# Graph neural network layer with gated edge messages and segment sums

A Trainium2 kernel in raw Bass, and a series of changes to it. Each change is traced through the code, then its result is given.

`setup` loads the weights and the edge lists and turns each destination into a `slot`, its offset from the base of a 128-node window. `node_prelude` normalizes the node rows, writes a gather table to DRAM and puts transposed rows into `aggT`. `edge_path` runs 403 units of 512 edges: Scalar and Vector split operands into high and low float32r parts, Tensor runs the two edge layers, GpSimd gathers table rows, and `segment` multiplies one-hot rows in `oh` with the messages to sum them into a PSUM window. Every fourth unit closes a window, which is transposed and added into `aggT`; `general_path` is a second route through DRAM, and `epilogue` applies the output layers. Within each block the engines have their own queues, and counting semaphores order every shared buffer, most of them two halves deep.

## The inputs

The reference program's inputs, by name, type and shape:

~~~text
x: float32 [6250, 256]
src: int32 [206250]
dst: int32 [206250]
edge_attr_65: float32 [206250, 65]
L0_gnn_W_e1: float32 [256, 64]
L0_gnn_b_e1: float32 [256]
L0_gnn_W_e2: float32 [256, 256]
L0_gnn_b_e2: float32 [256]
L0_gnn_W_le: float32 [256, 256]
L0_gnn_b_le: float32 [256]
L0_gnn_W_g1: float32 [256, 256]
L0_gnn_b_g1: float32 [256]
L0_gnn_ln_g: float32 [256]
L0_gnn_ln_b: float32 [256]
L0_gnn_W_g2: float32 [256, 256]
L0_gnn_b_g2: float32 [256]
~~~

## The kernel

This version passes the check below. Parts that the changes do not touch are left out, as marked.

~~~python
import concourse.bass as bass
from concourse import mybir
from contextlib import ExitStack
F32 = mybir.dt.float32
F32R = mybir.dt.float32r
I32 = mybir.dt.int32
ALU = mybir.AluOpType
ACT = mybir.ActivationFunctionType
AX = mybir.AxisListType
N = 6250
E = 206250
D = 256
F = 64
EPS = 1e-05
P = 128
NT = 49
NP = NT * P
LAST = N - (NT - 1) * P
ST = 125
NS = E // ST
TILES = (E + P - 1) // P
FULL = E // P
TAIL = E - FULL * P
UNITS = TILES // 4
GU = 4
GROUPS = (UNITS + GU - 1) // GU
GE = GU * 4 * P
TOP = NP - P
NR = 3
NX = 4
NODE_GROUPS = [(4 * g, min(4, NT - 4 * g)) for g in range((NT + 3) // 4)]
X_CHUNKS = [(7 * c, 7) for c in range(6)] + [(42, 6)]
def gnn(nc, x, src, dst, src_m, dst_m, pol_m, pol, first, attrT, W_e1T, b_e1, b_e1r, W_e2, b_e2, W_leT, b_le,
        W_g1T, b_g1, ln_g, ln_b, W_g2T, b_g2, out):
    ctx = ExitStack()
    with ctx:
        tables = nc.dram_tensor("gather_table", [NP, D], F32, kind="Internal").ap()
        aggd = nc.dram_tensor("aggregate_table", [NP + P, D], F32, kind="Internal").ap()
        def sb(name, shape, dt=F32, c=ctx):
            return c.enter_context(nc.sbuf_tensor(name, shape, dt))
        def sem(name, c=ctx):
            return c.enter_context(nc.semaphore(name))
        bank = [ctx.enter_context(nc.psum_tensor(f"bank{i}", [P, 512], F32)) for i in range(8)]
        ident = sb("ident", [P, P])
        ones = sb("ones", [P, P])
        iota_i = sb("iota_i", [P, P], I32)
        iota = sb("iota", [P, P])
        aggT = sb("aggT", [P, 2, NP])
        w1 = sb("w1", [P, D])
# ... lines 50 to 54 left out
        onr = sb("onr", [P, P], F32R)
        sidx = sb("sidx", [P, TILES], I32)
        slot = sb("slot", [P, TILES])
        gt = sb("gt", [P, TILES])
        base = sb("base", [P, GROUPS])
        base_i = sb("base_i", [1, GROUPS], I32)
        flag_i = sb("flag_i", [1, 1], I32)
        b1 = sb("b1", [P, 2])
        we2 = sb("we2", [P, 2, D])
        be2 = sb("be2", [P, 2])
        wle = sb("wle", [P, 2, D])
        wc = sb("wc", [P, 2, D])
        c2 = sb("c2", [1, D])
        ble = sb("ble", [P, D])
        wg1 = sb("wg1", [P, 2, D])
        bg1 = sb("bg1", [1, D])
        lng = sb("lng", [P, 2])
        lnb = sb("lnb", [P, 2])
        wg2 = sb("wg2", [P, 2, D])
        bg2 = sb("bg2", [P, D])
        st = sb("st", [P, NT, 6])
        mv = sb("mv", [P, NT, 2])
        rs = sb("rs", [P, NT])
        def setup():
            with ExitStack() as c:
                dst_i = sb("dst_i", [P, TILES], I32, c)
                first_i = sb("first_i", [P, GROUPS], I32, c)
                low2 = sb("low2", [P, 4], F32, c)
                bad = sb("bad", [P, 1], F32, c)
                s_w = sem("s_w", c)
                s_i = sem("s_i", c)
                s_m = sem("s_m", c)
                s_io = sem("s_io", c)
                s_z = sem("s_zp", c)
                s_c = sem("s_c", c)
                s_v = sem("s_v", c)
                s_bad = sem("s_bad", c)
                s_f = sem("s_f", c)
                block = c.enter_context(nc.Block())
                loads = [
                    (w1[0:F, :], W_e1T), (w1[F:P, :], W_e1T),
                    (btmp[64:65, :], b_e1r[None, :]), (btmp[96:97, :], b_e1r[None, :]),
                    (b1[:, :], b_e1),
                    (we2[:, :, :], W_e2.rearrange("(k p) n -> p k n", p=P)),
                    (be2[:, :], b_e2),
                    (wle[:, :, :], W_leT.rearrange("(k p) n -> p k n", p=P)),
                    (ble[:, :], b_le[None, :].broadcast_to([P, D])),
                    (wg1[:, :, :], W_g1T.rearrange("(k p) n -> p k n", p=P)),
                    (bg1[:, :], b_g1[None, :]),
                    (lng[:, :], ln_g),
                    (lnb[:, :], ln_b),
                    (wg2[:, :, :], W_g2T.rearrange("(k p) n -> p k n", p=P)),
                    (bg2[:, :], b_g2[None, :].broadcast_to([P, D])),
                ]
                edges = [
                    (dst_i[:, 0:FULL], dst_m), (dst_i[0:TAIL, FULL:TILES], dst[FULL * P:E][:, None]),
                    (sidx[:, 0:FULL], src_m), (sidx[0:TAIL, FULL:TILES], src[FULL * P:E][:, None]),
                    (gt[:, 0:FULL], pol_m), (gt[0:TAIL, FULL:TILES], pol[FULL * P:E][:, None]),
                    (first_i[:, :], first[None, :].broadcast_to([P, GROUPS])),
                ]
                @block.sync
                def _(eng):
                    for dst_ap, src_ap in loads:
                        eng.dma_start(dst_ap, src_ap).then_inc(s_w, 16)
                @block.scalar
                def _(eng):
                    eng.wait_ge(s_z, 3)
                    for dst_ap, src_ap in edges:
                        eng.dma_start(dst_ap, src_ap).then_inc(s_i, 16)
                @block.gpsimd
                def _(eng):
# ... lines 126 to 132 left out
                    eng.memset(w1r[:, 1, :].bitcast(F32), 0.0).then_inc(s_m, 1)
                    eng.iota(iota_i[:, :], pattern=[[1, P]], base=0, channel_multiplier=0).then_inc(s_io, 1)
                    eng.wait_ge(s_m, 1)
                    eng.affine_select(out=ident[:, :], in_=ident[:, :], compare_op=ALU.not_equal, fill=1.0,
                                      base=0, pattern=[[-1, P]], channel_multiplier=1)
                @block.tensor
                def _(eng):
# ... lines 140 to 149 left out
                    eng.wait_ge(s_m, 2)
                    eng.matmul(bank[2][0:1, 0:1], bad[:, 0:1], ones[:, 0:1], start=True, stop=True).then_inc(s_f, 1)
                @block.vector
                def _(eng):
                    n = [0]
                    def link(ins):
                        n[0] += 1
                        ins.then_inc(s_v, 1)
                        eng.wait_ge(s_v, n[0])
                    eng.wait_ge(s_io, 1)
                    eng.tensor_copy(iota[:, :], iota_i[:, :])
                    eng.memset(low2[:, :], 0.0)
                    eng.wait_ge(s_i, 16 * len(edges))
                    eng.tensor_copy(base[:, :], first_i[:, :])
                    eng.tensor_copy(slot[:, :], dst_i[:, :])
                    link(eng.tensor_scalar(gt[:, :], gt[:, :], 0.0, 1.0, ALU.max, ALU.min))
                    link(eng.tensor_scalar(gt[:, :], gt[:, :], 0.01, None, ALU.add))
                    link(eng.tensor_scalar(base[:, :], base[:, :], float(TOP), None, ALU.min))
                    eng.tensor_copy(base_i[:, :], base[0:1, :])
                    w = 4 * GU
                    m = FULL // w
                    sv = slot[:, 0:m * w].rearrange("p (g k) -> p g k", k=w)
                    bv = base[:, 0:m].rearrange("p (g k) -> p g k", k=1).broadcast_to([P, m, w])
                    eng.tensor_tensor(sv, sv, bv, ALU.subtract)
                    link(eng.tensor_scalar(slot[:, m * w:TILES], slot[:, m * w:TILES], base[:, m:m + 1], None, ALU.subtract))
                    eng.tensor_reduce(low2[:, 0:1], slot[:, 0:FULL], axis=AX.X, op=ALU.max)
                    eng.tensor_reduce(low2[:, 1:2], slot[:, 0:FULL], axis=AX.X, op=ALU.min)
                    eng.tensor_copy(low2[0:TAIL, 2:3], slot[0:TAIL, FULL:TILES])
                    link(eng.tensor_copy(low2[0:TAIL, 3:4], slot[0:TAIL, FULL:TILES]))
                    link(eng.tensor_scalar(low2[:, 0:4:2], low2[:, 0:4:2], float(P - 1), None, ALU.is_gt))
                    link(eng.tensor_scalar(low2[:, 1:4:2], low2[:, 1:4:2], 0.0, None, ALU.is_lt))
                    eng.tensor_reduce(bad[:, 0:1], low2[:, :], axis=AX.X, op=ALU.max).then_inc(s_bad, 1)
                    eng.tensor_scalar(slot[:, :], slot[:, :], -1.0, None, ALU.mult)
                    eng.wait_ge(s_c, 1)
                    eng.wait_ge(s_m, 2)
                    link(eng.tensor_copy(wc[:, :, :], bank[0][:, :].rearrange("p (k n) -> p k n", k=2)))
                    link(eng.tensor_copy(c2[:, :], bank[1][0:1, 0:D]))
                    eng.tensor_copy(c2r[0:1, :], c2[:, :])
                    eng.tensor_copy(wcr[:, 0, :, :], wc[:, :, :])
                    eng.tensor_copy(w1r[:, 0, :], w1[:, :])
                    link(eng.tensor_copy(btmr[64:65, :], btmp[64:65, :]))
                    link(eng.tensor_copy(btmr[96:97, :], btmp[96:97, :]))
                    eng.tensor_tensor(c2r[32:33, :], c2[:, :], c2r[0:1, :].bitcast(F32), ALU.subtract)
                    eng.tensor_tensor(wcr[:, 1, :, :], wc[:, :, :], wcr[:, 0, :, :].bitcast(F32), ALU.subtract)
                    eng.tensor_tensor(w1r[0:F, 1, :], w1[0:F, :], w1r[0:F, 0, :].bitcast(F32), ALU.subtract)
                    eng.tensor_copy(w1r[64:65, 1, :], btmp[64:65, :])
                    eng.tensor_tensor(w1r[96:97, 1, :], btmp[96:97, :], btmr[96:97, :].bitcast(F32), ALU.subtract)
                    eng.wait_ge(s_f, 1)
                    eng.tensor_copy(flag_i[:, :], bank[2][0:1, 0:1])
        def node_prelude(tag):
            with ExitStack() as c:
                x_sb = sb(f"x_sb{tag}", [P, NT, D], F32, c)
                xn = sb(f"xn{tag}", [P, 2, 4, D], F32, c)
                h = sb(f"h{tag}", [P, 2, 4, D], F32, c)
                hb = sb(f"hb{tag}", [P, 2, 4, D], F32, c)
                s_z = sem(f"s_z{tag}", c)
                s_x = [sem(f"s_x{tag}_{i}", c) for i in range(len(X_CHUNKS) + 1)]
                s_st = sem(f"s_st{tag}", c)
                s_ag = sem(f"s_ag{tag}", c)
                s_sq = sem(f"s_sq{tag}", c)
                s_rs = sem(f"s_rs{tag}", c)
# ... lines 211 to 218 left out
                def _(eng):
                    for i, (t, n) in enumerate(X_CHUNKS):
                        eng.dma_start(x_sb[:, t:t + n, :],
                                      x[t * P:(t + n) * P, :].rearrange("(t p) d -> p t d", p=P)).then_inc(s_x[i], 16)
                    eng.wait_ge(s_z, 1)
                    eng.dma_start(x_sb[0:LAST, NT - 1, :], x[(NT - 1) * P:N, :]).then_inc(s_x[-1], 16)
                    for g, (t, n) in enumerate(NODE_GROUPS):
                        eng.wait_ge(s_hb, g + 1)
                        eng.dma_start(tables[t * P:(t + n) * P, :].rearrange("(t p) d -> p t d", p=P),
                                      hb[:, g % 2, 0:n, :]).then_inc(s_o[g % 2], 16)
                    for i in range(2):
                        eng.wait_ge(s_o[i], 16 * len(range(i, len(NODE_GROUPS), 2)))
                @block.vector
                def _(eng):
# ... lines 233 to 242 left out
                    eng.wait_ge(s_ag, 1)
                    eng.tensor_scalar(rs[:, :], mv[:, :, 1], EPS, None, ALU.add).then_inc(s_ag, 1)
                    eng.wait_ge(s_sq, 1)
                    eng.reciprocal(rs[:, :], rs[:, :]).then_inc(s_rs, 1)
                    eng.wait_ge(s_rs, 1)
                    for g, (t, n) in enumerate(NODE_GROUPS):
                        if g >= 2:
                            eng.wait_ge(s_h, g - 1)
                        for k in range(n):
                            last = eng.tensor_scalar(xn[:, g % 2, k, :], x_sb[:, t + k, :], mv[:, t + k, 0:1],
                                                     rs[:, t + k:t + k + 1], ALU.subtract, ALU.mult)
                        last.then_inc(s_n, 1)
                def evacuate(eng, g):
                    t, n = NODE_GROUPS[g]
                    eng.wait_ge(s_t, g + 1)
                    for k in range(2):
                        last = eng.copy(aggT[:, k, t * P:(t + n) * P], bank[2 * (g % 2) + k][:, 0:n * P])
                    last.then_inc(s_e, 1)
                @block.scalar
                def _(eng):
                    eng.wait_ge(s_ag, 2)
                    eng.activation(rs[:, :], rs[:, :], ACT.Sqrt).then_inc(s_sq, 1)
                    for g, (t, n) in enumerate(NODE_GROUPS):
                        eng.wait_ge(s_n, g + 1)
                        if g >= 2:
                            eng.wait_ge(s_hb, g - 1)
                            eng.wait_ge(s_t, g - 1)
                        eng.activation(h[:, g % 2, 0:n, :], xn[:, g % 2, 0:n, :], ACT.Relu).then_inc(s_h, 1)
                        if g >= 1:
                            evacuate(eng, g - 1)
                    evacuate(eng, len(NODE_GROUPS) - 1)
                @block.gpsimd
                def _(eng):
                    for g, (t, n) in enumerate(NODE_GROUPS):
                        eng.wait_ge(s_h, g + 1)
                        if g >= 2:
                            eng.wait_ge(s_o[g % 2], 16 * (g // 2))
                        for k in range(n):
                            last = eng.tensor_tensor(hb[:, g % 2, k, :], h[:, g % 2, k, :], ble[:, :], ALU.add)
                        last.then_inc(s_hb, 1)
                @block.tensor
                def _(eng):
                    for g, (t, n) in enumerate(NODE_GROUPS):
                        eng.wait_ge(s_h, g + 1)
                        if g >= 2:
                            eng.wait_ge(s_e, g - 1)
                        for j in range(n):
                            for k in range(2):
                                last = eng.transpose(bank[2 * (g % 2) + k][:, j * P:j * P + P],
                                                     h[:, g % 2, j, k * P:k * P + P], ident[:, :])
                        last.then_inc(s_t, 1)
        def edge_path():
            with ExitStack() as c:
                raw = sb("raw", [F, NR, 1024], F32, c)
                m1 = sb("m1", [P, 2, 512], F32R, c)
                m2 = sb("m2", [P, 2, 512], F32R, c)
                hh = sb("hh", [P, 2, 2, 512], F32R, c)
                hl = sb("hl", [P, 2, 2, 512], F32R, c)
                hx = sb("hx", [P, NX, 4, D], F32, c)
                mh = sb("mh", [P, 2, 4, D], F32R, c)
                ml = sb("ml", [P, 2, 4, D], F32R, c)
                oh = sb("oh", [P, 2, 4, P], F32R, c)
                away = sb("away", [P, 2, 4, P], F32, c)
                agw = sb("agw", [P, 2, D], F32, c)
                r_load = [sem(f"r_load{i}", c) for i in range(NR)]
                r_hx = [sem(f"r_hx{i}", c) for i in range(NX)]
                r_m2 = sem("r_m2", c)
                r_rh = sem("r_rh", c)
                r_rl = sem("r_rl", c)
                r_l1 = sem("r_l1", c)
                r_hh = sem("r_hh", c)
                r_hl = sem("r_hl", c)
                r_l2 = sem("r_l2", c)
                r_t = sem("r_t", c)
                r_mh = sem("r_mh", c)
                r_ml = sem("r_ml", c)
                r_oh = sem("r_oh", c)
                r_aw = sem("r_aw", c)
                r_sg = sem("r_sg", c)
                r_ev = sem("r_ev", c)
                r_tr = sem("r_tr", c)
                r_ad = sem("r_ad", c)
                LA = [bank[0], bank[1]]
                LB = [bank[2], bank[3], bank[4], bank[5]]
                SG = [bank[6], bank[7]]
                block = c.enter_context(nc.Block())
                @block.sync
                def _(eng):
                    for n in range((UNITS + 1) // 2):
                        if n >= NR:
                            eng.wait_ge(r_rh, 2 * (n - NR) + 2)
                            eng.wait_ge(r_rl, 2 * (n - NR) + 2)
                        w = min(1024, E - 1024 * n)
                        eng.dma_start(raw[:, n % NR, 0:w], attrT[1:1 + F, 1024 * n:1024 * n + w]).then_inc(r_load[n % NR], 16)
                @block.gpsimd
                def _(eng):
                    for u in range(UNITS):
                        if u >= NX:
                            eng.wait_ge(r_t, 2 * (u - NX) + 2)
                        for j in range(4):
                            t = 4 * u + j
                            eng.indirect_dma_start(out=hx[:, u % NX, j, :], out_offset=None, in_=tables,
                                                   in_offset=bass.IndirectOffsetOnAxis(ap=sidx[:, t:t + 1], axis=0)
                                                   ).then_inc(r_hx[u % NX], 16)
                def part(u):
                    return raw[:, (u // 2) % NR, 512 * (u % 2):512 * (u % 2) + 512]
                def loaded(eng, u):
                    eng.wait_ge(r_load[(u // 2) % NR], 16 * ((u // 2) // NR + 1))
                @block.scalar
                def _(eng):
                    def raw_high(u):
                        loaded(eng, u)
                        if u >= 2:
                            eng.wait_ge(r_l1, 2 * (u - 2) + 2)
                        eng.copy(m1[0:F, u % 2, :], part(u))
                        eng.copy(m2[0:F, u % 2, :], part(u)).then_inc(r_rh, 1)
                    def hidden_high(u):
                        if u >= 2:
                            eng.wait_ge(r_l2, 2 * (u - 2) + 2)
                        for k in range(2):
                            eng.wait_ge(r_l1, 2 * u + k + 1)
                            eng.activation(hh[:, u % 2, k, :], LA[k][:, :], ACT.Relu).then_inc(r_hh, 1)
                    def message_high(u):
                        if u >= 2:
                            eng.wait_ge(r_sg, u - 1)
                        for q in range(2):
                            eng.wait_ge(r_t, 2 * u + q + 1)
                            eng.activation(mh[:, u % 2, 2 * q:2 * q + 2, :],
                                           LB[(2 * u + q) % 4][:, :].rearrange("p (j n) -> p j n", j=2),
                                           ACT.Relu).then_inc(r_mh, 1)
                    def onehot(u):
                        if u >= 2:
                            eng.wait_ge(r_oh, u - 1)
                        for j in range(4):
                            t = 4 * u + j
                            last = eng.activation(away[:, u % 2, j, :], iota[:, :], ACT.Abs, bias=slot[:, t:t + 1])
                        last.then_inc(r_aw, 1)
                    def onehot_end(u):
                        eng.wait_ge(r_aw, u + 1)
                        if u >= 2:
                            eng.wait_ge(r_sg, u - 1)
                        eng.activation(oh[:, u % 2, :, :], away[:, u % 2, :, :], ACT.Relu, bias=1.0,
                                       scale=-1.0).then_inc(r_oh, 1)
                    def window_out(g):
                        eng.wait_ge(r_sg, min(GU * g + GU, UNITS))
                        if g >= 2:
                            eng.wait_ge(r_tr, g - 1)
                        eng.copy(agw[:, g % 2, :], SG[g % 2][:, 0:D]).then_inc(r_ev, 1)
                    raw_high(0)
                    raw_high(1)
                    hidden_high(0)
                    for u in range(UNITS):
                        if u + 1 < UNITS:
                            hidden_high(u + 1)
                        if u + 2 < UNITS:
                            raw_high(u + 2)
                        onehot(u)
                        message_high(u)
                        onehot_end(u)
                        if u % GU == 0 and u >= GU:
                            window_out(u // GU - 1)
                    window_out(GROUPS - 1)
                @block.vector
                def _(eng):
                    def raw_low(u):
                        loaded(eng, u)
                        eng.wait_ge(r_rh, u + 1)
                        eng.tensor_tensor(m1[F:P, u % 2, :], part(u), m1[0:F, u % 2, :].bitcast(F32),
                                          ALU.subtract).then_inc(r_rl, 1)
                    def hidden_low(u):
                        if u >= 2:
                            eng.wait_ge(r_l2, 2 * (u - 2) + 2)
                        for k in range(2):
                            eng.wait_ge(r_hh, 2 * u + k + 1)
                            eng.scalar_tensor_tensor(out=hl[:, u % 2, k, :], in0=LA[k][:, :], scalar=0.0,
                                                     in1=hh[:, u % 2, k, :].bitcast(F32),
                                                     op0=ALU.max, op1=ALU.subtract).then_inc(r_hl, 1)
                    def total(u):
                        eng.wait_ge(r_hx[u % NX], 64 * (u // NX + 1))
                        for q in range(2):
                            eng.wait_ge(r_l2, 2 * u + q + 1)
                            for j in range(2):
                                t = 4 * u + 2 * q + j
                                b = LB[(2 * u + q) % 4][:, D * j:D * j + D]
                                last = eng.scalar_tensor_tensor(out=b, in0=b, scalar=gt[:, t:t + 1],
                                                                in1=hx[:, u % NX, 2 * q + j, :],
                                                                op0=ALU.mult, op1=ALU.add)
                            last.then_inc(r_t, 1)
                    def message_low(u):
                        if u >= 2:
                            eng.wait_ge(r_sg, u - 1)
                        for q in range(2):
                            eng.wait_ge(r_mh, 2 * u + q + 1)
                            eng.scalar_tensor_tensor(out=ml[:, u % 2, 2 * q:2 * q + 2, :].rearrange("p j n -> p (j n)"),
                                                     in0=LB[(2 * u + q) % 4][:, :], scalar=0.0,
                                                     in1=mh[:, u % 2, 2 * q:2 * q + 2, :].rearrange("p j n -> p (j n)").bitcast(F32),
                                                     op0=ALU.max, op1=ALU.subtract).then_inc(r_ml, 1)
                    def window_add(g):
                        b0 = eng.value_load(base_i[0:1, g:g + 1], min_val=0, max_val=TOP)
                        eng.wait_ge(r_tr, g + 1)
                        if g >= 1:
                            eng.wait_ge(r_ad, g)
                        to = aggT[:, :, bass.ds(b0, P)]
                        eng.tensor_tensor(to, to, SG[g % 2][:, 0:2 * P].rearrange("p (k n) -> p k n", k=2),
                                          ALU.add).then_inc(r_ad, 1)
                    eng.memset(m2[64:P, :, :].bitcast(F32), 0.0).then_inc(r_m2, 1)
                    eng.wait_ge(r_m2, 1)
                    eng.memset(m2[64:65, :, :].bitcast(F32), 1.0)
                    eng.memset(m2[96:97, :, :].bitcast(F32), 1.0).then_inc(r_m2, 1)
                    raw_low(0)
                    raw_low(1)
                    hidden_low(0)
                    for u in range(UNITS):
                        if u + 1 < UNITS:
                            hidden_low(u + 1)
                        if u + 2 < UNITS:
                            raw_low(u + 2)
                        total(u)
                        message_low(u)
                        if u % GU == 2 and u >= GU:
                            window_add(u // GU - 1)
                    if (UNITS - 1) % GU < 2:
                        window_add(GROUPS - 2)
                    window_add(GROUPS - 1)
                @block.tensor
                def _(eng):
                    def first_layer(u):
                        eng.wait_ge(r_rl, u + 1)
                        if u == 0:
                            eng.wait_ge(r_m2, 2)
                        for k in range(2):
                            if u >= 1:
                                eng.wait_ge(r_hl, 2 * (u - 1) + k + 1)
                            eng.matmul(LA[k][:, :], w1r[:, 0, k * P:k * P + P], m1[:, u % 2, :], start=True, stop=False)
                            eng.matmul(LA[k][:, :], w1r[:, 1, k * P:k * P + P], m2[:, u % 2, :],
                                       start=False, stop=True).then_inc(r_l1, 1)
                    def second_layer(u):
                        eng.wait_ge(r_hh, 2 * u + 2)
                        eng.wait_ge(r_hl, 2 * u + 2)
                        for q in range(2):
                            if u >= 2:
                                eng.wait_ge(r_ml, 2 * (u - 2) + q + 1)
                            for j in range(2):
                                o = LB[(2 * u + q) % 4][:, D * j:D * j + D]
                                e0 = (2 * q + j) * P
                                eng.matmul(o, onr[:, :], c2r[:, :], start=True, stop=False)
# ... lines 489 to 494 left out
                    def segment(u):
                        g = u // GU
                        eng.wait_ge(r_ml, 2 * u + 2)
                        eng.wait_ge(r_oh, u + 1)
                        if u % GU == 0 and g >= 2:
                            eng.wait_ge(r_ad, g - 1)
                        ends = u % GU == GU - 1 or u == UNITS - 1
                        for j in range(4):
                            o = SG[g % 2][:, 0:D]
                            eng.matmul(o, oh[:, u % 2, j, :], mh[:, u % 2, j, :], start=(u % GU == 0 and j == 0), stop=False)
                            last = eng.matmul(o, oh[:, u % 2, j, :], ml[:, u % 2, j, :], start=False, stop=(ends and j == 3))
                        last.then_inc(r_sg, 1)
                    def window_turn(g):
                        eng.wait_ge(r_ev, g + 1)
                        for k in range(2):
                            last = eng.transpose(SG[g % 2][:, k * P:k * P + P], agw[:, g % 2, k * P:k * P + P], ident[:, :])
                        last.then_inc(r_tr, 1)
# ... lines 512 to 524 left out
        def general_path(tag):
            with ExitStack() as c:
# ... lines 527 to 554 left out
                with nc.Block() as block:
                    @block.vector
                    def _(eng):
                        eng.memset(zz[:, :, :], 0.0).then_inc(s0, 1)
                        eng.wait_ge(s2, 1)
                        eng.tensor_copy(tr[:, :], tr_i[:, :])
                    @block.gpsimd
                    def _(eng):
                        eng.memset(low[:, :], 1.0).then_inc(s1, 1)
                        eng.iota(tr_i[:, :], pattern=[[0, 1]], base=NP, channel_multiplier=1).then_inc(s2, 1)
                        eng.wait_ge(s1, 1)
                        eng.affine_select(out=low[:, :], in_=low[:, :], compare_op=ALU.is_gt, fill=0.0,
                                          base=0, pattern=[[-1, P]], channel_multiplier=1)
                    @block.sync
                    def _(eng):
                        eng.wait_ge(s0, 1)
                        for t in range(0, NT + 1, 2):
                            eng.dma_start(aggd[t * P:(t + 2) * P, :].rearrange("(t p) d -> p t d", p=P),
                                          zz[:, :, :]).then_inc(s3, 16)
                        eng.wait_ge(s3, 16 * len(range(0, NT + 1, 2)))
# ... lines 575 to 585 left out
                with nc.Fori(0, NS) as i:
                    with nc.Block() as block:
                        @block.sync
                        def _(eng):
                            for s in every:
                                eng.sem_clear(s)
                        @block.gpsimd
                        def _(eng):
                            eng.dma_reset(range(sg.num, sg.num + 1))
                            eng.dma_reset(range(s_sc.num, s_sc.num + 1))
                            eng.sem_clear(sg)
                            eng.sem_clear(s_sc)
                    with nc.Block() as block:
                        @block.sync
                        def _(eng):
                            e0 = i * ST
                            eng.dma_start(raw[:, :], attrT[1:1 + F, bass.ds(e0, ST)]).then_inc(sl, 16)
                            eng.dma_start(pl[:, :], pol[bass.ds(e0, ST)][:, None]).then_inc(sl, 16)
                            eng.dma_start(si[:, :], src[bass.ds(e0, ST)][:, None]).then_inc(sl, 16)
                            eng.dma_start(di[:, :], dst[bass.ds(e0, ST)][:, None]).then_inc(sl, 16)
                            eng.dma_start(dbi[:, :], dst[bass.ds(e0, ST)][None, :].broadcast_to([ST, ST])).then_inc(sl, 16)
                        @block.gpsimd
                        def _(eng):
                            eng.wait_ge(sl, 80)
                            eng.indirect_dma_start(out=hx[:, :], out_offset=None, in_=tables,
                                                   in_offset=bass.IndirectOffsetOnAxis(ap=si[:, 0:1], axis=0)).then_inc(sg, 16)
                            eng.wait_ge(s_ss, 1)
                            eng.indirect_dma_start(out=aggd,
                                                   out_offset=bass.IndirectOffsetOnAxis(ap=ti[:, 0:1], axis=0),
                                                   in_=ssum[:, :], in_offset=None, compute_op=ALU.add).then_inc(s_sc, 16)
                            eng.wait_ge(s_sc, 16)
                        @block.tensor
                        def _(eng):
                            eng.wait_ge(sl, 80)
                            for k in range(2):
                                last = eng.matmul(bank[k][:, 0:ST], w1[0:F, k * P:k * P + P], raw[:, :], start=True, stop=True)
                            last.then_inc(s_l1, 1)
                            eng.wait_ge(s_hid, 1)
                            for k in range(2):
                                eng.matmul(bank[2][0:ST, 0:D], hid[:, k, :], wc[:, k, :], start=(k == 0), stop=False)
                            eng.matmul(bank[2][0:ST, 0:D], ones[0:1, 0:ST], c2[:, :], start=False, stop=True).then_inc(s_l2, 1)
                            eng.wait_ge(s_ms, 1)
                            eng.matmul(bank[3][0:ST, 0:D], eq[:, :], msr[:, :], start=True, stop=True).then_inc(s_sum, 1)
                        @block.scalar
                        def _(eng):
                            eng.wait_ge(s_l1, 1)
                            for k in range(2):
                                last = eng.activation(hid[:, k, :], bank[k][:, 0:ST], ACT.Relu, bias=b1[:, k:k + 1])
                            last.then_inc(s_hid, 1)
                        @block.vector
                        def _(eng):
                            n = [0]
                            def link(ins):
                                n[0] += 1
                                ins.then_inc(s_v, 1)
                                eng.wait_ge(s_v, n[0])
                            eng.wait_ge(sl, 80)
                            link(eng.tensor_scalar(gate[:, :], pl[:, :], 0.0, 1.0, ALU.max, ALU.min))
                            link(eng.tensor_scalar(gate[:, :], gate[:, :], 0.01, None, ALU.add))
                            link(eng.tensor_copy(df[:, :], di[:, :]))
                            link(eng.tensor_copy(dbf[:, :], dbi[:, :]))
                            link(eng.tensor_scalar(eq[:, :], dbf[:, :], df[:, 0:1], None, ALU.is_equal))
                            link(eng.tensor_tensor(lm[:, :], eq[:, :], low[0:ST, 0:ST], ALU.mult))
                            link(eng.tensor_reduce(cnt[:, :], lm[:, :], axis=AX.X, op=ALU.max))
                            link(eng.tensor_tensor(dl[:, :], tr[0:ST, :], df[:, :], ALU.subtract))
                            link(eng.tensor_tensor(dup[:, :], dl[:, :], cnt[:, :], ALU.mult))
                            link(eng.tensor_tensor(tf[:, :], dup[:, :], df[:, :], ALU.add))
                            link(eng.tensor_copy(ti[:, :], tf[:, :]))
                            eng.wait_ge(s_l2, 1)
                            eng.wait_ge(sg, 16)
                            link(eng.scalar_tensor_tensor(out=msg[:, :], in0=bank[2][0:ST, 0:D], scalar=gate[:, 0:1],
                                                          in1=hx[:, :], op0=ALU.mult, op1=ALU.add))
                            eng.tensor_scalar(msr[:, :], msg[:, :], 0.0, None, ALU.max).then_inc(s_ms, 1)
                            eng.wait_ge(s_sum, 1)
                            eng.tensor_copy(ssum[:, :], bank[3][0:ST, 0:D]).then_inc(s_ss, 1)
# ... lines 661 to 666 left out
                    def _(eng):
                        for t in range(NT):
                            if t >= 2:
                                eng.wait_ge(s_at, t - 1)
                            eng.dma_start(ag[:, t % 2, :], aggd[t * P:(t + 1) * P, :]).then_inc(s_al[t % 2], 16)
                    @block.tensor
                    def _(eng):
                        for t in range(NT):
                            eng.wait_ge(s_al[t % 2], 16 * (t // 2 + 1))
                            if t >= 2:
                                eng.wait_ge(s_ad, t - 1)
                            for k in range(2):
                                last = eng.transpose(bank[t % 2][:, k * P:k * P + P], ag[:, t % 2, k * P:k * P + P], ident[:, :])
                            last.then_inc(s_at, 1)
                    @block.vector
                    def _(eng):
                        for t in range(NT):
                            eng.wait_ge(s_at, t + 1)
                            to = aggT[:, :, t * P:(t + 1) * P]
                            eng.tensor_tensor(to, bank[t % 2][:, 0:2 * P].rearrange("p (k n) -> p k n", k=2), to,
                                              ALU.add).then_inc(s_ad, 1)
        def epilogue():
            with ExitStack() as c:
# ... lines 690 to 717 left out
                    def down(g):
                        t, n = NODE_GROUPS[g]
                        eng.wait_ge(s_r, g + 1)
                        for j in range(n):
                            q = t + j
                            if q >= 4:
                                eng.wait_ge(s_y, q - 3)
                            for k in range(2):
                                last = eng.matmul(bank[4 + q % 4][:, 0:D], rT[:, g % 2, k, j * P:j * P + P],
                                                  wg2[:, k, :], start=(k == 0), stop=(k == 1))
                            last.then_inc(s_g2, 1)
# ... lines 729 to 742 left out
                def _(eng):
# ... lines 744 to 750 left out
                    eng.wait_ge(s_ag, 1)
                    eng.tensor_scalar(rs[:, :], mv[:, :, 1], EPS, None, ALU.add).then_inc(s_ag, 1)
                    eng.wait_ge(s_sq, 1)
                    eng.reciprocal(rs[:, :], rs[:, :]).then_inc(s_rs, 1)
                    eng.wait_ge(s_rs, 1)
                    def finish(g):
                        t, n = NODE_GROUPS[g]
                        for j in range(n):
                            eng.wait_ge(s_xb, t + j + 1)
                            eng.wait_ge(s_g2, t + j + 1)
                            eng.tensor_tensor(x_sb[:, t + j, :], bank[4 + (t + j) % 4][:, 0:D], x_sb[:, t + j, :],
                                              ALU.add).then_inc(s_y, 1)
                    for g, (t, n) in enumerate(NODE_GROUPS):
                        for j in range(n):
                            last = eng.tensor_scalar(g1[:, t + j, :], g1[:, t + j, :], mv[:, t + j, 0:1],
                                                     rs[:, t + j:t + j + 1], ALU.subtract, ALU.mult)
                        last.then_inc(s_n, 1)
                        if g >= 2:
# ... lines 769 to 772 left out
                def _(eng):
                    eng.memset(x_sb[96:P, NT - 1, :], 0.0).then_inc(s_z, 1)
                    eng.wait_ge(s_x, 32)
                    for t in range(NT):
                        eng.tensor_tensor(x_sb[:, t, :], x_sb[:, t, :], bg2[:, :], ALU.add).then_inc(s_xb, 1)
                @block.scalar
                def _(eng):
# ... lines 780 to 784 left out
                    for g, (t, n) in enumerate(NODE_GROUPS):
# ... lines 786 to 789 left out
                        for k in range(2):
                            last = eng.activation(rT[:, g % 2, k, 0:n * P], bank[2 * (g % 2) + k][:, 0:n * P], ACT.Relu,
                                                  bias=lnb[:, k:k + 1], scale=lng[:, k:k + 1])
                        last.then_inc(s_r, 1)
                @block.sync
# ... lines 795 to 816 left out
def kernel(**inputs):
# ... lines 818 to 838 left out
    for name, a in data:
        a = _np.ascontiguousarray(a)
        arrays[f"in_{name}"] = a
        args.append(nc.dram_tensor(f"in_{name}", a.shape, _mybir.dt.from_np(a.dtype), kind="ExternalInput").ap())
    o = nc.dram_tensor("out_0", (N, D), _mybir.dt.float32, kind="ExternalOutput").ap()
# ... lines 844 to 847 left out
~~~

## The check

Each version is built for the chip and then run in the instruction-level simulator with its race detector on. The run must end, and the outputs must be finite and agree with the reference within bounds. A version can fail by a data race (a PSUM bank conflict among them), a semaphore race, a deadlock, NaN or inf, wrong values, a read of memory that it has not written, or a refusal by the build. The simulator fills memory that was never written with NaN and refuses most reads of bytes that still belong to an earlier tile.

## Change 1, to the kernel above

~~~diff
--- before.py
+++ after.py
@@ -417,6 +417,13 @@
                             eng.scalar_tensor_tensor(out=hl[:, u % 2, k, :], in0=LA[k][:, :], scalar=0.0,
                                                      in1=hh[:, u % 2, k, :].bitcast(F32),
                                                      op0=ALU.max, op1=ALU.subtract).then_inc(r_hl, 1)
+                    def onehot(u):
+                        if u >= 2:
+                            eng.wait_ge(r_sg, u - 1)
+                        for j in range(4):
+                            t = 4 * u + j
+                            last = eng.tensor_scalar(oh[:, u % 2, j, :], iota[:, :], slot[:, t:t + 1], None, ALU.is_equal)
+                        last.then_inc(r_oh, 1)
                     def total(u):
                         eng.wait_ge(r_hx[u % NX], 64 * (u // NX + 1))
                         for q in range(2):
@@ -457,6 +464,7 @@
                             hidden_low(u + 1)
                         if u + 2 < UNITS:
                             raw_low(u + 2)
+                        onehot(u)
                         total(u)
                         message_low(u)
                         if u % GU == 2 and u >= GU:
~~~

The change defines an `onehot` on Vector that compares `iota` with `slot` into `oh` and raises `r_oh`, and calls it before `total(u)`, with Scalar's `onehot` and `onehot_end` kept. Two things are to be checked: whether every write of `oh[:, u % 2]` is ordered against the other engine's writes and `segment`'s reads, and whether `r_oh` at `u + 1` means that unit `u`'s `oh` is complete.

Scalar's `onehot_end(u)` writes `oh[:, u % 2, :, :]` after `message_high(u)`; Vector's `onehot(u)` writes the same half before `total(u)`. In unit 0, `message_high(0)` waits for `r_t` at 1 and 2, which `total(0)` raises from behind `onehot(0)`, and the Trainium skill's page "PSUM — Partial Sum Buffer" states that Vector's queue is strict FIFO. So Scalar's write follows Vector's. `segment(0)` reads the half once `r_ml` is 2 and `r_oh` is 1. `r_ml` at 2 follows `r_mh` at 2, the second activation of `message_high(0)`; Scalar's write of `oh` is the activation after that one. Only `r_oh` can order it before the read.

`r_oh` gets two increments per unit, one from each engine. In unit 0 Vector's alone makes it 1, so the first matmul of `segment(0)` may read `oh` while Scalar has yet to write it. That is a data race.

`setup` also leaves `slot` negated, so Vector's `ALU.is_equal` matches only slot 0. That spoils values wherever `segment` reads Vector's rows, but the race stands in unit 0, before any output is compared.

Verdict: it fails with a data race.

Result: the version failed with a data race.

~~~text
RaceCondition: Single-core race (core 0)
READ(oh) without proper synchronization with prior op WRITE(oh) which is Activation instruction #64, but this READ is only synchronized with Activation instructions through #63.
Prior Instruction I-6559 : ACT Activation wait:S[r_aw]>=1 out=[dt.float32r@oh_set:[[1024, 128], [1, 512]]] in=[dt.float32@away_set:[[1024, 128], [1, 512]], 1, -1, 0] func=ActivationFunctionType.Relu  update:S[r_oh]++1
Current Instruction I-27463 :  PE Matmult wait:S[r_oh]>=1 out=[dt.float32@bank6_set:[[512, 128], [1, 256]]] in=[dt.float32r@mh_set:[[2048, 128], [1, 256]], dt.float32r@oh_set:[[1024, 128], [1, 128]]] start_tensor_calc=True stop_tensor_calc=False tile_size=(128, 128) tile_position=(0, 0) 
~~~

## Change 2, to the kernel above

~~~diff
--- before.py
+++ after.py
@@ -179,7 +179,6 @@
                     link(eng.tensor_scalar(low2[:, 0:4:2], low2[:, 0:4:2], float(P - 1), None, ALU.is_gt))
                     link(eng.tensor_scalar(low2[:, 1:4:2], low2[:, 1:4:2], 0.0, None, ALU.is_lt))
                     eng.tensor_reduce(bad[:, 0:1], low2[:, :], axis=AX.X, op=ALU.max).then_inc(s_bad, 1)
-                    eng.tensor_scalar(slot[:, :], slot[:, :], -1.0, None, ALU.mult)
                     eng.wait_ge(s_c, 1)
                     eng.wait_ge(s_m, 2)
                     link(eng.tensor_copy(wc[:, :, :], bank[0][:, :].rearrange("p (k n) -> p k n", k=2)))
~~~

The change removes from `setup` the Vector `tensor_scalar` that multiplies `slot` by -1.0. Two things are to be checked: whether `slot` has the sign that Scalar's `onehot` needs when it takes `slot[:, t:t + 1]` as the bias of `ACT.Abs` over `iota`, and whether the `link` waits on `s_v` still match the increments that reach that semaphore.

In `setup`, `slot` is a copy of `dst_i` from which `base` is subtracted, so inside a window it holds whole numbers from 0 to 127. The Trainium skill's page "ScalarE: Activation LUTs" gives an activation as the function of scale times input plus bias. `onehot` therefore puts `iota + slot` through `ACT.Abs` into `away`, and `onehot_end` takes `ACT.Relu` of 1 minus `away`. `iota` runs from 0 to 127, so the sum is 0 only where both terms are 0, and from 1 upward the Relu gives 0. An edge with slot 5 gets a row of zeros where it needs a 1 in column 5. `segment` then adds nothing for it.

The removed instruction stood outside `link`: it raised no semaphore and did not advance `n`. The 11 `link` calls still pair increment and wait one to one, and `bad` is reduced from `slot` ahead of the removed line. No wait changes.

Only the first node of each window receives messages, so `aggT` lacks most of the sums and the output is wrong.

Verdict: it gives wrong values.

Result: the version gave wrong values.

~~~text
output 0 (6250, 256): relative error 5.352e-01 (under 2e-2 is asked for); farthest at (220, 10): 1.0764392614364624 for -1.2978004217147827
~~~

## Change 3, to the kernel above

~~~diff
--- before.py
+++ after.py
@@ -179,7 +179,6 @@
                     link(eng.tensor_scalar(low2[:, 0:4:2], low2[:, 0:4:2], float(P - 1), None, ALU.is_gt))
                     link(eng.tensor_scalar(low2[:, 1:4:2], low2[:, 1:4:2], 0.0, None, ALU.is_lt))
                     eng.tensor_reduce(bad[:, 0:1], low2[:, :], axis=AX.X, op=ALU.max).then_inc(s_bad, 1)
-                    eng.tensor_scalar(slot[:, :], slot[:, :], -1.0, None, ALU.mult)
                     eng.wait_ge(s_c, 1)
                     eng.wait_ge(s_m, 2)
                     link(eng.tensor_copy(wc[:, :, :], bank[0][:, :].rearrange("p (k n) -> p k n", k=2)))
@@ -302,7 +301,6 @@
                 mh = sb("mh", [P, 2, 4, D], F32R, c)
                 ml = sb("ml", [P, 2, 4, D], F32R, c)
                 oh = sb("oh", [P, 2, 4, P], F32R, c)
-                away = sb("away", [P, 2, 4, P], F32, c)
                 agw = sb("agw", [P, 2, D], F32, c)
                 r_load = [sem(f"r_load{i}", c) for i in range(NR)]
                 r_hx = [sem(f"r_hx{i}", c) for i in range(NX)]
@@ -317,7 +315,6 @@
                 r_mh = sem("r_mh", c)
                 r_ml = sem("r_ml", c)
                 r_oh = sem("r_oh", c)
-                r_aw = sem("r_aw", c)
                 r_sg = sem("r_sg", c)
                 r_ev = sem("r_ev", c)
                 r_tr = sem("r_tr", c)
@@ -370,19 +367,6 @@
                             eng.activation(mh[:, u % 2, 2 * q:2 * q + 2, :],
                                            LB[(2 * u + q) % 4][:, :].rearrange("p (j n) -> p j n", j=2),
                                            ACT.Relu).then_inc(r_mh, 1)
-                    def onehot(u):
-                        if u >= 2:
-                            eng.wait_ge(r_oh, u - 1)
-                        for j in range(4):
-                            t = 4 * u + j
-                            last = eng.activation(away[:, u % 2, j, :], iota[:, :], ACT.Abs, bias=slot[:, t:t + 1])
-                        last.then_inc(r_aw, 1)
-                    def onehot_end(u):
-                        eng.wait_ge(r_aw, u + 1)
-                        if u >= 2:
-                            eng.wait_ge(r_sg, u - 1)
-                        eng.activation(oh[:, u % 2, :, :], away[:, u % 2, :, :], ACT.Relu, bias=1.0,
-                                       scale=-1.0).then_inc(r_oh, 1)
                     def window_out(g):
                         eng.wait_ge(r_sg, min(GU * g + GU, UNITS))
                         if g >= 2:
@@ -396,9 +380,7 @@
                             hidden_high(u + 1)
                         if u + 2 < UNITS:
                             raw_high(u + 2)
-                        onehot(u)
                         message_high(u)
-                        onehot_end(u)
                         if u % GU == 0 and u >= GU:
                             window_out(u // GU - 1)
                     window_out(GROUPS - 1)
@@ -417,6 +399,13 @@
                             eng.scalar_tensor_tensor(out=hl[:, u % 2, k, :], in0=LA[k][:, :], scalar=0.0,
                                                      in1=hh[:, u % 2, k, :].bitcast(F32),
                                                      op0=ALU.max, op1=ALU.subtract).then_inc(r_hl, 1)
+                    def onehot(u):
+                        if u >= 2:
+                            eng.wait_ge(r_sg, u - 1)
+                        for j in range(4):
+                            t = 4 * u + j
+                            last = eng.tensor_scalar(oh[:, u % 2, j, :], iota[:, :], slot[:, t:t + 1], None, ALU.is_equal)
+                        last.then_inc(r_oh, 1)
                     def total(u):
                         eng.wait_ge(r_hx[u % NX], 64 * (u // NX + 1))
                         for q in range(2):
@@ -457,6 +446,7 @@
                             hidden_low(u + 1)
                         if u + 2 < UNITS:
                             raw_low(u + 2)
+                        onehot(u)
                         total(u)
                         message_low(u)
                         if u % GU == 2 and u >= GU:
~~~

The change moves the one-hot build from Scalar to one `ALU.is_equal` per tile on Vector, and drops `away`, `r_aw` and the negation of `slot`. Two things are to be checked: whether Vector's wait for `r_sg` at `u - 1` protects `oh[:, u % 2]` and depends only on work issued before it, and whether `slot` holds the values that equality with `iota` requires.

In `onehot(u)` four `tensor_scalar` instructions write `oh[:, u % 2]` behind `eng.wait_ge(r_sg, u - 1)`. `segment` raises `r_sg` once per unit on its last matmul, so that count covers `segment(u - 2)`, the half's previous reader. `segment(u - 2)` waits for `r_ml` at `2u - 2` from `message_low(u - 2)` and `r_oh` at `u - 1` from `onehot(u - 2)`, both issued on Vector two iterations earlier. Where `u - 2` is `4g` and `g` is 2 or more, it also needs `r_ad` at `g - 1` from `window_add(g - 2)`, issued in iteration `4g - 2`. All of these stand ahead of `onehot(u)`. `message_low(u)` already asked for the same count, so the new wait delays only `total(u)`; its `r_t` goes to `message_high(u)`, which asks for that count first itself, and to the gather for unit `u + 4`, which only `total(u + 4)` uses. So the wait closes no circle. The fourth instruction is the only one per unit that raises `r_oh`.

`slot` keeps `dst_i` minus `base`, whole numbers that fp32 holds exactly, since the negation is gone. Each row of `iota` counts 0 to 127. `ALU.is_equal` gives 1 in column `slot` and 0 elsewhere, the value of Relu(1 - |iota - slot|) at whole numbers. `bad` is taken from `slot` in lines that stay. `segment` reads the same rows.

Verdict: it passes the check.

Result: the version passed the check.
